# Start-up semaphore credits of the graph-convolution pass on the Vector engine

A Trainium2 kernel in raw Bass, reviewed for correctness before it was run.

## The reference

~~~python
import numpy as np
import jax
import jax.numpy as jnp
def _softmax(x, axis=-1):
    return jax.nn.softmax(x, axis=axis)
def _gelu(x):
    return jax.nn.gelu(x, approximate=True)
def _silu(x):
    return jax.nn.silu(x)
def _sigmoid(x):
    return jax.nn.sigmoid(x)
def _layernorm(x, axis=-1, eps=1e-05):
    m = jnp.mean(x, axis=axis, keepdims=True)
    v = jnp.var(x, axis=axis, keepdims=True)
    return (x - m) / jnp.sqrt(v + eps)
def _scatter_add(tgt, idx, src, axis=0):
    return tgt.at[idx].add(src)
def _segment_sum(src, seg, n):
    return jax.ops.segment_sum(src, seg, n)
kernel_name = 'mk_gnn_resnorm_d2_gnn_r8_24be26'
def setup_inputs(seed: int=0):
    np.random.seed(seed)
    _w = jnp.asarray
    def _rec_inputs():
        import jax
        import jax.numpy as jnp
        _gk = jax.random.key(seed)
        x = -0.000202 + 1 * jax.random.normal(jax.random.fold_in(_gk, 1), (12500, 64), jnp.float32)
        _s = jax.random.randint(jax.random.fold_in(_gk, 2), (100000,), 0, 12500, jnp.int32)
        _d = jax.random.randint(jax.random.fold_in(_gk, 3), (100000,), 0, 12500, jnp.int32)
        _loop = jnp.arange(12500, dtype=jnp.int32)
        src = jnp.concatenate([_s, _d, _loop])
        dst = jnp.concatenate([_d, _s, _loop])
        _o = jnp.argsort(dst, stable=True)
        src = src[_o]
        dst = dst[_o]
        edge_attr_16 = -5.3897e-05 + 0.999841 * jax.random.normal(jax.random.fold_in(_gk, 11), (212500, 16), jnp.float32)
        return (x, src, dst, edge_attr_16)
    x, src, dst, edge_attr_16 = _rec_inputs()
    def _L0_gnn_setup():
        import jax, jax.numpy as jnp
        import numpy as np
        N, E, D, ED, H, O = (12500, 200000, 64, 16, 64, 64)
        key = jax.random.key(seed)
        ks = jax.random.split(key, 8)
        fan_in = 2 * D + ED
        s = 1.0 / np.sqrt(fan_in)
        return {'x': jax.random.normal(ks[0], (N, D), dtype=jnp.float32), 'edge_attr': jax.random.normal(ks[1], (E, ED), dtype=jnp.float32), 'edge_index': jax.random.randint(ks[2], (2, E), 0, N, dtype=jnp.int32), 'W1': jax.random.normal(ks[3], (fan_in, H), dtype=jnp.float32) * s, 'b1': jnp.zeros((H,), dtype=jnp.float32), 'W2': jax.random.normal(ks[4], (2 * H + ED, H), dtype=jnp.float32) * s, 'b2': jnp.zeros((H,), dtype=jnp.float32), 'W3': jax.random.normal(ks[5], (2 * H + ED, O), dtype=jnp.float32) * s, 'b3': jnp.zeros((O,), dtype=jnp.float32)}
    _L0_gnn_all = _L0_gnn_setup()
    _L0_gnn_in = {k: v for k, v in _L0_gnn_all.items() if k in ('W1', 'b1', 'W2', 'b2', 'W3', 'b3')}
    del _L0_gnn_all
    def _L1_gnn_setup():
        import jax, jax.numpy as jnp
        import numpy as np
        N, E, F, FE, L = (6250, 100000, 64, 16, 2)
        AVG_DEG_LOG = float(np.log(17.0))
        EPS_STD = 1e-05
        EPS_BN = 1e-05
        def _pna_layer(x, src, dst, edge_attr, We, be, Wp, bp, Wo, bo, Wl, bl, g, b):
            n = x.shape[0]
            e = edge_attr @ We.T + be
            m = jnp.concatenate([x[dst], x[src], e], axis=-1) @ Wp.T + bp
            ones = jnp.ones((m.shape[0],), x.dtype)
            cnt = jax.ops.segment_sum(ones, dst, n)
            ssum = jax.ops.segment_sum(m, dst, n)
            denom = jnp.maximum(cnt, 1.0)[:, None]
            mean = ssum / denom
            mean_sq = jax.ops.segment_sum(m * m, dst, n) / denom
            std = jnp.sqrt(jnp.maximum(mean_sq - mean * mean, 0.0) + EPS_STD)
            mn = jax.ops.segment_min(m, dst, n)
            mn = jnp.where(jnp.isfinite(mn), mn, 0.0)
            mx = jax.ops.segment_max(m, dst, n)
            mx = jnp.where(jnp.isfinite(mx), mx, 0.0)
            agg = jnp.concatenate([mean, mn, mx, std, ssum], axis=-1)
            deg = jnp.maximum(cnt, 1.0)[:, None]
            amp = jnp.log(deg + 1.0) / AVG_DEG_LOG
            att = AVG_DEG_LOG / jnp.log(deg + 1.0)
            out = jnp.concatenate([agg, agg * amp, agg * att], axis=-1)
            out = jnp.concatenate([x, out], axis=-1) @ Wo.T + bo
            out = out @ Wl.T + bl
            mu = out.mean(axis=0)
            var = out.var(axis=0)
            out = (out - mu) / jnp.sqrt(var + EPS_BN) * g + b
            return jax.nn.relu(out)
        key = jax.random.key(seed)
        ks = jax.random.split(key, 13)
        s = 0.05
        return {'x': jax.random.normal(ks[0], (N, F), jnp.float32), 'edge_index': jax.random.randint(ks[1], (2, E), 0, N, dtype=jnp.int32), 'edge_attr': jax.random.normal(ks[2], (E, FE), jnp.float32), 'W_edge': s * jax.random.normal(ks[3], (L, F, FE), jnp.float32), 'b_edge': s * jax.random.normal(ks[4], (L, F), jnp.float32), 'W_pre': s * jax.random.normal(ks[5], (L, F, 3 * F), jnp.float32), 'b_pre': s * jax.random.normal(ks[6], (L, F), jnp.float32), 'W_post': s * jax.random.normal(ks[7], (L, F, 16 * F), jnp.float32), 'b_post': s * jax.random.normal(ks[8], (L, F), jnp.float32), 'W_lin': s * jax.random.normal(ks[9], (L, F, F), jnp.float32), 'b_lin': s * jax.random.normal(ks[10], (L, F), jnp.float32), 'bn_gamma': jnp.ones((L, F), jnp.float32), 'bn_beta': jnp.zeros((L, F), jnp.float32)}
    _L1_gnn_all = _L1_gnn_setup()
    _L1_gnn_in = {k: v for k, v in _L1_gnn_all.items() if k in ('W_edge', 'b_edge', 'W_pre', 'b_pre', 'W_post', 'b_post', 'W_lin', 'b_lin', 'bn_gamma', 'bn_beta')}
    del _L1_gnn_all
    return {'x': x, 'src': src, 'dst': dst, 'edge_attr_16': edge_attr_16, 'L0_gnn_W1': _L0_gnn_in['W1'], 'L0_gnn_b1': _L0_gnn_in['b1'], 'L0_gnn_W2': _L0_gnn_in['W2'], 'L0_gnn_b2': _L0_gnn_in['b2'], 'L0_gnn_W3': _L0_gnn_in['W3'], 'L0_gnn_b3': _L0_gnn_in['b3'], 'L1_gnn_W_edge': _L1_gnn_in['W_edge'], 'L1_gnn_b_edge': _L1_gnn_in['b_edge'], 'L1_gnn_W_pre': _L1_gnn_in['W_pre'], 'L1_gnn_b_pre': _L1_gnn_in['b_pre'], 'L1_gnn_W_post': _L1_gnn_in['W_post'], 'L1_gnn_b_post': _L1_gnn_in['b_post'], 'L1_gnn_W_lin': _L1_gnn_in['W_lin'], 'L1_gnn_b_lin': _L1_gnn_in['b_lin'], 'L1_gnn_bn_gamma': _L1_gnn_in['bn_gamma'], 'L1_gnn_bn_beta': _L1_gnn_in['bn_beta']}
def reference(x, src, dst, edge_attr_16, L0_gnn_W1, L0_gnn_b1, L0_gnn_W2, L0_gnn_b2, L0_gnn_W3, L0_gnn_b3, L1_gnn_W_edge, L1_gnn_b_edge, L1_gnn_W_pre, L1_gnn_b_pre, L1_gnn_W_post, L1_gnn_b_post, L1_gnn_W_lin, L1_gnn_b_lin, L1_gnn_bn_gamma, L1_gnn_bn_beta):
    import jax
    import jax.numpy as jnp
    def _L0_gnn_ref(x, edge_attr, edge_index, W1, b1, W2, b2, W3, b3):
        import jax, jax.numpy as jnp
        import numpy as np
        N, E, D, ED, H, O = (12500, 200000, 64, 16, 64, 64)
        src = edge_index[0]
        dst = edge_index[1]
        n_nodes = x.shape[0]
        def conv(h, W, b):
            m = jnp.concatenate([h[dst], h[src], edge_attr], axis=1) @ W + b
            return jax.ops.segment_sum(m, dst, num_segments=n_nodes)
        h = jax.nn.relu(conv(x, W1, b1))
        h = jax.nn.relu(conv(h, W2, b2))
        return conv(h, W3, b3)
    def _L1_gnn_ref(x, edge_index, edge_attr, W_edge, b_edge, W_pre, b_pre, W_post, b_post, W_lin, b_lin, bn_gamma, bn_beta):
        import jax, jax.numpy as jnp
        import numpy as np
        N, E, F, FE, L = (6250, 100000, 64, 16, 2)
        AVG_DEG_LOG = float(np.log(17.0))
        EPS_STD = 1e-05
        EPS_BN = 1e-05
        def _pna_layer(x, src, dst, edge_attr, We, be, Wp, bp, Wo, bo, Wl, bl, g, b):
            n = x.shape[0]
            e = edge_attr @ We.T + be
            m = jnp.concatenate([x[dst], x[src], e], axis=-1) @ Wp.T + bp
            ones = jnp.ones((m.shape[0],), x.dtype)
            cnt = jax.ops.segment_sum(ones, dst, n)
            ssum = jax.ops.segment_sum(m, dst, n)
            denom = jnp.maximum(cnt, 1.0)[:, None]
            mean = ssum / denom
            mean_sq = jax.ops.segment_sum(m * m, dst, n) / denom
            std = jnp.sqrt(jnp.maximum(mean_sq - mean * mean, 0.0) + EPS_STD)
            mn = jax.ops.segment_min(m, dst, n)
            mn = jnp.where(jnp.isfinite(mn), mn, 0.0)
            mx = jax.ops.segment_max(m, dst, n)
            mx = jnp.where(jnp.isfinite(mx), mx, 0.0)
            agg = jnp.concatenate([mean, mn, mx, std, ssum], axis=-1)
            deg = jnp.maximum(cnt, 1.0)[:, None]
            amp = jnp.log(deg + 1.0) / AVG_DEG_LOG
            att = AVG_DEG_LOG / jnp.log(deg + 1.0)
            out = jnp.concatenate([agg, agg * amp, agg * att], axis=-1)
            out = jnp.concatenate([x, out], axis=-1) @ Wo.T + bo
            out = out @ Wl.T + bl
            mu = out.mean(axis=0)
            var = out.var(axis=0)
            out = (out - mu) / jnp.sqrt(var + EPS_BN) * g + b
            return jax.nn.relu(out)
        src, dst = (edge_index[0], edge_index[1])
        for l in range(L):
            x = _pna_layer(x, src, dst, edge_attr, W_edge[l], b_edge[l], W_pre[l], b_pre[l], W_post[l], b_post[l], W_lin[l], b_lin[l], bn_gamma[l], bn_beta[l])
        return x
    edge_index = jnp.stack([src, dst])
    x = _layernorm(x + _L0_gnn_ref(x, edge_attr_16, edge_index, L0_gnn_W1, L0_gnn_b1, L0_gnn_W2, L0_gnn_b2, L0_gnn_W3, L0_gnn_b3), axis=-1)
    x = _layernorm(x + _L1_gnn_ref(x, edge_index, edge_attr_16, L1_gnn_W_edge, L1_gnn_b_edge, L1_gnn_W_pre, L1_gnn_b_pre, L1_gnn_W_post, L1_gnn_b_post, L1_gnn_W_lin, L1_gnn_b_lin, L1_gnn_bn_gamma, L1_gnn_bn_beta), axis=-1)
    return x
_drawn_inputs = setup_inputs
def setup_inputs(seed=0):
    import zlib
    import numpy as np
    out = dict(_drawn_inputs(seed))
    spreads = {'L0_gnn_b1': (0.0, 0.1),
     'L0_gnn_b2': (0.0, 0.537),
     'L0_gnn_b3': (0.0, 0.8),
     'L1_gnn_bn_gamma': (1.0, 0.2),
     'L1_gnn_bn_beta': (0.0, 0.1)}
    factors = {'L1_gnn_b_edge': 4.025, 'L1_gnn_b_post': 8.0, 'L1_gnn_b_lin': 8.0}
    for name, (base, spread) in spreads.items():
        noise = np.random.default_rng([zlib.crc32(name.encode()), seed]).standard_normal(out[name].shape)
        drawn = base * np.exp(spread * noise) if base else spread * noise
        out[name] = jnp.asarray(drawn.astype(out[name].dtype))
    for name, factor in factors.items():
        out[name] = (out[name] * factor).astype(out[name].dtype)
    return out
~~~

## The kernel before

This version failed with a data race:

~~~text
RaceCondition: Single-core race (core 0)
WRITE(scratch_6) without proper synchronization with prior op WRITE(scratch_6) which is DVE instruction #129, but this WRITE is only synchronized with DVE instructions through #109.
Prior Instruction I-3746 : DVE Memset out=[dt.float32@scratch_6_set:[[20, 1], [1, 1]]] mode=Const constant=0  update:S[s_by_feature_6]++1
Current Instruction I-3748 : DVE Memset out=[dt.float32@scratch_6_set:[[20, 1], [1, 1]]] mode=Const constant=0  update:S[s_by_feature_6]++1
~~~

Parts that the change does not touch are left out, as marked.

~~~python
from contextlib import ExitStack
import numpy as np
import concourse.bass as bass
from concourse import mybir
F32 = mybir.dt.float32
I32 = mybir.dt.int32
I16 = mybir.dt.int16
BF16 = mybir.dt.bfloat16
F16 = mybir.dt.float16
ALU = mybir.AluOpType
ACT = mybir.ActivationFunctionType
AX_X = mybir.AxisListType.X
N, E, D, FE = 12500, 212500, 64, 16
P = 128
G = 8
GE = G * P
SLOTS = 4
NG = -(-E // (GE * SLOTS)) * SLOTS
EP = NG * GE
CH = 512
NCH = -(-N // CH)
NP = NCH * CH
assert N + P <= NP
B = CH // P
BLOCKS = -(-N // P)
QUAD = 4
QUADS = NP // P // QUAD
HB = QUADS * QUAD
TURNS = NG // SLOTS
KC = D + 3 * FE + 1
GC = 11
KINDS = "EPEP"
TURN = len(KINDS)
POS_P = [p for p in range(TURN) if KINDS[p] == "P"]
POS_E = [p for p in range(TURN) if KINDS[p] == "E"]
OF_E = slice(POS_E[0], None, 2)
OF_P = slice(POS_P[0], None, 2)
NQ = len(POS_E)
KT = 38
NGC = TURN * KT
NE = NQ * KT
GEC = GC * P
COLS = NGC * GC
SRC_COLS = COLS + TURN * GC
EA_COLS = COLS + 2 * GC
assert COLS * P >= E and COLS * P >= EP
WIN = 11
HI_A = 46
HI_B = BLOCKS - 2 * HI_A
SUB_B = 6
WX = 4
PARTS = 3 * D
RESET = -float(2.0 ** 127)
EPS_LN = 1e-5
EPS_STD = 1e-5
EPS_BN = 1e-5
AVG_LOG = float(np.log(17.0))
LAYERS = 2
def gate(eng):
    eng.nop(nofuse=True)
class Chip:
# ... lines 62 to 64 left out
    def scope(self, ctx):
# ... lines 66 to 68 left out
        sb = lambda name, shape, dt=F32: ctx.enter_context(nc.sbuf_tensor(name + tag, shape, dt))
        ps = lambda name, shape, dt=F32: ctx.enter_context(nc.psum_tensor(name + tag, shape, dt))
        sems = []
        def sem(name):
            sems.append(nc.alloc_semaphore(name + tag))
# ... lines 74 to 167 left out
def prepare(chip, x_pad, src_cols, dst_pad, dst_cols, heads, col_ends, col_heads, firsts, slot_heads, flags, parts,
            kept, weights):
    nc = chip.nc
    LINE = EP // P
    PIECE = 20
    PIECES = HB // PIECE
    with ExitStack() as ctx:
# ... lines 175 to 228 left out
        s_start = sem("s_start")
        s_kept = sem("s_kept")
        s_x = [sem(f"s_x{i}") for i in (0, 1)]
        s_high = sem("s_high")
# ... lines 233 to 245 left out
        def _(sp):
# ... lines 247 to 270 left out
            for rows_of_it, tile in ((kept.ends, pna_ends), (kept.regs, pna_regs)):
                sp.dma_start(rows_of_it, tile[:, :, :]).then_inc(s_kept, 16)
            count = 32
            for layer, w in enumerate(ws):
                sp.wait_ge(steps[layer].s_done, 1)
                sp.wait_ge(steps[layer].s_one, 2)
                for rows_of_it, tile in zip(kept.weights[layer], w.tiles):
                    sp.dma_start(rows_of_it, tile.ap()).then_inc(s_kept, 16)
                    count += 16
            sp.wait_ge(s_kept, count)
            sp.wait_ge(s_flags, 16)
            sp.wait_ge(s_parts, 16 * PIECES)
# ... lines 283 to 528 left out
def conv_pass(chip, layer, table, src_cols, ea_cols, W, bias, out_rows, counted, degree_rows=None):
# ... lines 530 to 533 left out
    H = len(hots)
    nth = {pos: n for n, pos in enumerate(hots)}
    M = KC if first else D
    WINDOWS, BASE = (0 if first else 2), 4
    EM = NQ * GC
    SPLIT = 2 * HI_A * WIN
    BANK = HI_A * WIN
    EA = 3 * FE + 1
    WIDE = PARTS + EA + 1 if first else PARTS
    with ExitStack() as ctx:
# ... lines 544 to 565 left out
        wsum = sb("wsum", [KC, D + 1])
        scratch = sb("scratch", [1, 20])
        far = sb("far", [P, 6, GC])
        near = sb("near", [P, GC])
# ... lines 570 to 584 left out
        s_hot = sem("s_hot")
        s_part = sem("s_part")
        s_by_place = sem("s_by_place")
        s_by_feature = sem("s_by_feature")
        s_added = sem("s_added")
        s_hot_x = sem("s_hot_x")
# ... lines 591 to 601 left out
        s_adj_end = sem("s_adj_end")
        s_kept = sem("s_kept")
        s_load = [sem(f"s_load{i}") for i in (0, 1)]
        s_z = sem("s_z")
        s_zs = sem("s_zs")
# ... lines 607 to 648 left out
        def _(sp):
# ... lines 650 to 658 left out
            def keep(k, q):
# ... lines 660 to 663 left out
                sp.dma_start(counted[bass.ds(k * NQ + q, 1)].rearrange("a p n -> (a p) n"),
                             adj[:, q % 2, :, :].rearrange("p h n -> p (h n)")).then_inc(s_kept, 16)
            def bring(k, q):
                sp.wait_ge(s_z, k * NQ + (q + 1))
                gate(sp)
                sp.dma_start(adj[:, q % 2, :, :].rearrange("p h n -> p (h n)"),
                             counted[bass.ds(k * NQ + q, 1)].rearrange("a p n -> (a p) n")).then_inc(s_load[q % 2], 16)
            def further(k, pos, m, x):
                sp.wait_ge(s_added_x, x)
# ... lines 673 to 695 left out
            if first:
                sp.wait_ge(s_kept, 32 + 16 * NE)
        @block.gpsimd
        def _(pool):
# ... lines 700 to 708 left out
            with pool.Fori(0, KT) as k:
                for p, pos in enumerate(POS_P):
                    pool.wait_ge(s_idx[p], k + 1)
                    pool.wait_ge(s_part, k * H + (nth[pos] + 1))
                    gate(pool)
                    for j in range(GC):
# ... lines 715 to 719 left out
        def _(pe):
# ... lines 721 to 782 left out
            def turn(k, pos):
# ... lines 784 to 788 left out
                gate(pe)
                by_feature(n).then_inc(s_by_feature, 1)
            def by_window(k, pos, slot):
                n = nth[pos]
# ... lines 793 to 796 left out
                gate(pe)
                products(pos, slot).then_inc(s_part, 1)
            def dense(k, q, count=True, between=None):
                for i in range(GC):
# ... lines 801 to 820 left out
                    if i == 0 and not first:
                        pe.wait_ge(s_load[(q + 1) % 2], k * (16 * NQ) + 16 * ((q + 1) // 2 + 1 - q % 2))
                        gate(pe)
                    for hi in range(i * BLOCKS // GC, (i + 1) * BLOCKS // GC):
# ... lines 825 to 892 left out
        def _(act):
# ... lines 894 to 903 left out
            def evacuate(k, q):
                act.wait_ge(s_kept, k * (16 * NQ) + (16 * q + 16))
                for i in range(GC):
                    m = q * GC + i
# ... lines 908 to 911 left out
            def copy_places(k, pos):
                n = nth[pos]
                act.wait_ge(s_part, k * H + (H + n + 1))
                act.wait_ge(s_by_feature, k * H + (n + 1))
                gate(act)
                cols = slice(0, WIDE) if pos in POS_P else slice(PARTS, PARTS + EA)
# ... lines 918 to 929 left out
                  .then_inc(s_far_adj, 1)
                act.wait_ge(s_far_z, x)
                nc.scalar.copy(zs[0:WX, :], p_z[0:WX, 0:PARTS]).then_inc(s_far_zs, 1)
            def stage(n):
                act.wait_ge(s_sums, n + 1)
                gate(act)
                nc.scalar.copy(sums[:, :], acc[0:KC, bass.ds(n * (QUAD * P), QUAD * P)]).then_inc(s_sums_in, 1)
                act.wait_ge(s_turned, n + 1)
                nc.scalar.copy(h_t[:, :], p_z[0:D, 0:QUAD * P]).then_inc(s_h_t, 1)
                act.wait_ge(s_sums, n + 2)
                act.wait_ge(s_conv, n + 1)
                nc.scalar.copy(part_s[:, :, :].rearrange("p b f -> p (b f)"), p_part[:, 0:QUAD * (D + 1)])\
                  .then_inc(s_part_s, 1)
            def nodes(k):
                def summed():
                    act.wait_ge(s_added, k * H + 1)
                    act.wait_ge(s_dense_added, k * NQ + 2)
                finished_quads(chip, act, k - 1, stage, summed)
            further_windows_of(act, further)
            far_turns(act, far)
            with act.Fori(0, KT) as k:
                for pos in range(TURN):
                    if pos in POS_P:
                        p = POS_P.index(pos)
                        act.wait_ge(s_row[p], k * (16 * GC) + 16 * GC)
                        gate(act)
                        nc.scalar.copy(idx[:, p, :], chip.src[:, bass.ds(k * (TURN * GC) + (TURN + pos) * GC, GC)])\
                          .then_inc(s_idx[p], 1)
                        copy_places(k, pos)
                        if pos == POS_P[-1]:
                            nodes(k)
                    else:
                        q = POS_E.index(pos)
                        if first:
                            copy_places(k, pos)
                            evacuate(k, q)
                        copy_z(k, q)
            copy_z(KT, 0)
            nodes(KT)
        @block.vector
        def _(v):
            def place_of(k, n):
                return k * TURN + (hots[n] + 2) if n < H else k * TURN + (TURN + hots[n - H] + 2)
            def build_hot(k, n):
                places = chip.place[:, bass.ds(place_of(k, n), 1), :].rearrange("p a j -> p (a j)")
                return v.tensor_tensor(hot[:, n % 2], chip.ramp16[:, :].unsqueeze(1).broadcast_to([P, GC, P]),
                                       places.unsqueeze(2).broadcast_to([P, GC, P]), ALU.is_equal)
            def build_beyond(m):
                for j in range(GC):
                    ins = v.tensor_scalar(rare_hot[:, j, :], chip.ramp16[:, :], near[:, j:j + 1],
                                          chip.shifts[:, bass.ds(m, 1)], ALU.subtract, ALU.is_equal)
                return ins
            def split_in_three(of, to, s, count):
                part = lambda m: to[:, :, m * FE:(m + 1) * FE]
                v.tensor_copy(part(0), of).then_inc(s, 1)
                v.wait_ge(s, count + 1)
                v.tensor_tensor(of, of, part(0), ALU.subtract).then_inc(s, 1)
                v.wait_ge(s, count + 2)
                v.tensor_copy(part(1), of).then_inc(s, 1)
                v.wait_ge(s, count + 3)
                v.tensor_tensor(part(2), of, part(1), ALU.subtract).then_inc(s, 1)
            def split_ea(k, n):
                b, pos = n % 2, hots[n % H]
                to = data[:, POS_P.index(pos), :, PARTS:] if pos in POS_P else dense_ea
                v.wait_ge(s_ea[b], k * (16 * TURN // 2) + 16 * (n // 2 + 1))
                split_in_three(ea[:, b], to, s_ea_step, k * (4 * TURN) + 4 * n)
            def prepare_hot(k, n, begun=True):
                if begun:
                    v.wait_ge(s_part, k * H + (H + n - 1))
                if first:
                    split_ea(k, n)
                build_hot(k, n).then_inc(s_hot, 1)
            def window(base, n, width=P):
                at = v.snap((base + n * width).with_bounds(min_val=0, max_val=NP - P))
                return bass.ds(at, P)
            def finish(k, pos):
                n = nth[pos]
                base = v.value_load(chip.cregs[0:1, BASE, bass.ds(k * TURN + (pos + 1), 1)], min_val=0, max_val=N)
                rows, at = (slice(0, M), M) if pos in POS_P else (slice(D, KC), EA)
                to = acc[rows, window(base, 0)]
                v.wait_ge(s_by_feature, k * H + (n + 2))
                v.wait_ge(s_added, k * H + (n + 1))
                v.wait_ge(s_dense_added, k * NQ + (dense_before(pos + 1) + 1))
                v.tensor_tensor(to, to, p_node[0:at, 2 * P:3 * P], ALU.add).then_inc(s_added, 1)
            def further(k, pos, m, x):
                rows, at = (slice(0, M), M) if pos in POS_P else (slice(D, KC), EA)
                base = v.value_load(chip.cregs[0:1, BASE, bass.ds(k * TURN + (pos + 1), 1)], min_val=0, max_val=N)
                to = acc[rows, window(base, m)]
                if first:
                    v.wait_ge(s_ea_x, x * 16)
                    split_in_three(rare_ea[:, :, :], rare_data[:, :, PARTS:], s_ea_step_x, x * 4 - 4)
                v.tensor_copy(near[:, :].unsqueeze(1), chip.place[:, bass.ds(k * TURN + (pos + 2), 1), :]).then_inc(s_near, 1)
                v.wait_ge(s_near, x)
                if first:
                    v.wait_ge(s_ea_step_x, x * 4)
                build_beyond(m).then_inc(s_hot_x, 1)
                v.wait_ge(s_part_x, x)
                v.tensor_tensor(to, to, p_part[0:at, 0:P], ALU.add).then_inc(s_added_x, 1)
                v.wait_ge(s_added_x, x + 1)
            def pair(k, q, i):
                m = q * GC + i
                if i == 0:
                    at = bass.ds(k * NQ + (q + 1), 1)
                    gate(v)
                    digits = chip.lo[:, at, :].rearrange("p a j -> p (a j)")
                    v.tensor_copy(code[:, q % 2, :].unsqueeze(1), chip.code[:, at, :]).then_inc(s_code, 1)
                    v.tensor_tensor(low_hot[:, q % 2], chip.ramp16[:, :].unsqueeze(1).broadcast_to([P, GC, P]),
                                    digits.unsqueeze(2).broadcast_to([P, GC, P]), ALU.is_equal)
                    v.wait_ge(s_code, k * NQ + (q + 1))
                v.wait_ge(s_count, k * EM + (m + 1))
                v.tensor_scalar(high_hot[:, m % 2, :], chip.iota16[:, :], code[:, q % 2, i:i + 1], None, ALU.is_equal)\
                 .then_inc(s_pair, 1)
            def evacuate_end(k, q, part):
                i, n = (0, SUB_B) if part == 0 else (SUB_B, GC - SUB_B)
                v.wait_ge(s_count, k * EM + (q * GC + i + n + 2))
                if part == 0:
                    v.wait_ge(s_kept, k * (16 * NQ) + (16 * q + 16))
                to = adj[:, q % 2, 2 * HI_A:, i * WIN:(i + n) * WIN].rearrange("p h (s w) -> p s h w", w=WIN)
                v.tensor_copy(to, p_end[:, 0:n * HI_B * WIN].rearrange("p (s h w) -> p s h w", s=n, w=WIN))\
                 .then_inc(s_adj_end, 1)
            def place_slots(k, q):
                v.tensor_scalar(to_window[:, :], chip.ramp[:, :], chip.slots[:, bass.ds(k * NQ + q, 1)], None,
                                ALU.is_equal).then_inc(s_to_window, 1)
            def finish_dense(k, q, added):
                base = v.value_load(chip.eregs[0:1, 2, bass.ds(k * NQ + q, 1)], min_val=0, max_val=N)
                to = lambda m: acc[0:D, window(base, m, WX)]
                v.wait_ge(s_dense, k * NQ + (q + 1))
                v.wait_ge(s_added, added)
                v.wait_ge(s_dense_added, k * NQ + (q + 1))
                v.tensor_tensor(to(0), to(0), p_node[0:D, 0:P], ALU.add).then_inc(s_dense_added, 1)
            def far_windows(k, q, m, x):
                entry = k * NQ + (q + 1)
                base = v.value_load(chip.eregs[0:1, 2, bass.ds(entry, 1)], min_val=0, max_val=N)
                to = acc[0:D, window(base, m - 1, WX)]
                col = lambda n: far[:, n, :]
                step = lambda n: v.wait_ge(s_far, x * 6 + (n - 6))
                gate(v)
                v.tensor_scalar(col(0).unsqueeze(1), chip.place[:, bass.ds(k * TURN + (POS_E[q] + 2), 1), :],
                                chip.shifts[:, bass.ds((m - 1) >> 5, 1)],
                                chip.near_shifts[:, bass.ds((m - 1) & 31, 1)], ALU.add, ALU.add).then_inc(s_far, 1)
                v.tensor_scalar(col(1).unsqueeze(1), chip.code[:, bass.ds(entry, 1), :], -float(WX),
                                float(1 - WX), ALU.mult, ALU.add)
                v.tensor_copy(col(5).unsqueeze(1), chip.lo[:, bass.ds(entry, 1), :])
                step(1)
                v.tensor_scalar(col(2), col(0), 0.0, None, ALU.is_ge).then_inc(s_far, 1)
                step(2)
                v.scalar_tensor_tensor(out=col(2), in0=col(0), scalar=float(WX), in1=col(2),
                                       op0=ALU.is_lt, op1=ALU.mult).then_inc(s_far, 1)
                v.tensor_tensor(col(3), col(1), col(0), ALU.add).then_inc(s_far, 1)
                step(4)
                v.tensor_tensor(col(4), col(3), col(2), ALU.mult).then_inc(s_far, 1)
                step(5)
                v.tensor_scalar(col(4), col(4), -1.0, None, ALU.add).then_inc(s_far, 1)
                step(6)
                for i in range(GC):
                    if i:
                        v.wait_ge(s_far_count, x * GC + (i - GC))
                    v.tensor_scalar(far_low[:, :], chip.ramp16[:, :], far[:, 5, i:i + 1], None, ALU.is_equal)
                    v.tensor_scalar(far_high, chip.iota16[:, 0:BLOCKS * WX], far[:, 4, i:i + 1], None,
                                    ALU.is_equal).then_inc(s_far_pair, 1)
                v.wait_ge(s_far_dense, x)
                v.tensor_tensor(to, to, p_node[0:D, 0:P], ALU.add).then_inc(s_far_added, 1)
                v.wait_ge(s_far_added, x + 1)
            def rows(n):
                to = out[:, bass.ds((n & 1) * QUAD, QUAD), :]
                part = lambda m: out[:, bass.ds((n & 1) * QUAD, QUAD), m * D:(m + 1) * D]
                own = p_node[:, 0:QUAD * D].rearrange("p (b f) -> p b f", b=QUAD)
                v.wait_ge(s_part_s, n + 2)
                v.wait_ge(s_own, n + 1)
                v.wait_ge(s_h, n)
                v.tensor_tensor(conv[:, :, :], own, part_s[:, :, D:D + 1].broadcast_to([P, QUAD, D]), ALU.mult)\
                 .then_inc(s_step, 1)
                v.wait_ge(s_out, n * 16 + 16)
                if last:
                    v.wait_ge(s_step, n + 1)
                    gate(v)
                    v.tensor_tensor(to, conv[:, :, :], part_s[:, :, 0:D], ALU.add).then_inc(s_conv, 1)
                    v.wait_ge(s_conv, n + 2)
                    v.memset(scratch[:, 0:1], 0.0).then_inc(s_h, 1)
                    return
                v.wait_ge(s_step, n * 4 + 1)
                v.tensor_tensor(conv[:, :, :], conv[:, :, :], part_s[:, :, 0:D], ALU.add).then_inc(s_conv, 1)
                v.wait_ge(s_conv, n + 2)
                gate(v)
                v.tensor_scalar(part(0), conv[:, :, :], 0.0, None, ALU.max).then_inc(s_step, 1)
                v.wait_ge(s_step, n * 4 + 2)
                gate(v)
                v.scalar_tensor_tensor(out=conv[:, :, :], in0=conv[:, :, :], scalar=0.0, in1=part(0),
                                       op0=ALU.max, op1=ALU.subtract).then_inc(s_step, 1)
                v.wait_ge(s_step, n * 4 + 3)
                gate(v)
                v.tensor_copy(part(1), conv[:, :, :]).then_inc(s_step, 1)
                v.wait_ge(s_step, n * 4 + 4)
                gate(v)
                v.tensor_tensor(part(2), conv[:, :, :], part(1), ALU.subtract).then_inc(s_h, 1)
            def nodes(k):
                finished_quads(chip, v, k - 1, rows)
                v.memset(scratch[:, 1:2], 0.0).then_inc(s_nodes, 1)
            begun = ((s_hot, H), (s_count, 2), (s_adj, 2), (s_adj_end, 1), (s_dense_added, 1), (s_added_x, 1),
                     (s_far_added, 1), (s_sums, 1), (s_part_s, 1), (s_conv, 1), (s_out, 32), (s_nodes, 1), (s_z, 1),
                     (s_kept, 32), (s_load[1], 16))
            for n, (s, count) in enumerate(begun):
                v.memset(scratch[:, n + 2:n + 3], 0.0).then_inc(s, count)
            if first:
                v.memset(data[:, :, :, WIDE - 2:], 1.0)
                v.memset(dense_ea[:, :, EA - 1:EA], 1.0)
                v.memset(adj[:, 1], 0.0)
                v.memset(adj[:, 0, :, GC * WIN:], 0.0)
            v.memset(scratch[:, 0:1], 0.0).then_inc(s_by_feature, 1)
            v.memset(by_place[:, :], 0.0).then_inc(s_by_place, 1)
            v.memset(scratch[:, 0:1], 0.0).then_inc(s_by_feature, 1)
            for n in (0, 1):
                prepare_hot(0, n, False)
            if first:
                for i in (0, 1):
                    pair(0, 0, i)
            v.memset(acc[0:M, :], 0.0).then_inc(s_added, 1)
            v.wait_ge(s_added, 1)
            if degrees:
                degrees.vector(v)
            further_windows_of(v, further)
            far_turns(v, far_windows)
            with v.Fori(0, KT) as k:
                for pos in range(TURN):
                    if pos in POS_P:
                        if first:
                            for i in (0, 1):
                                pair(k, (pos + 1) // 2, i)
                        prepare_hot(k, nth[pos] + 2)
                        for q in done_with(pos):
                            finish_dense(k, q, k * H + (nth[pos] + 1))
                        if pos == POS_P[-1]:
                            nodes(k)
                            finish(k, pos)
                    else:
                        q = POS_E.index(pos)
                        if pos - 1 in POS_P:
                            finish(k, pos - 1)
                        if first:
                            prepare_hot(k, nth[pos] + 2)
                            for i in range(2, GC):
                                pair(k, q, i)
                                if i == 3:
                                    finish(k, pos)
                                    place_slots(k, q)
                                if i == SUB_B:
                                    evacuate_end(k, q, 0)
                            evacuate_end(k, q, 1)
                        else:
                            place_slots(k, q)
            place_slots(KT, 0)
            finish_dense(KT, 0, KT * H + 1)
            nodes(KT)
def pipeline(eng, *stages):
    deep = max(lag for lag, _ in stages)
    start = deep + 2
    pairs = (NCH - start) // 2
    def turn(t):
        for lag, body in stages:
            if 0 <= t - lag < NCH:
                body(t - lag, (t - lag) % 2, (t - lag) // 2)
    for t in range(start):
        turn(t)
    with eng.Fori(0, pairs) as k:
        for t in (start, start + 1):
            for lag, body in stages:
                c = t - lag
                body(k * 2 + c, c % 2, k + c // 2)
    for t in range(start + 2 * pairs, NCH + deep):
        turn(t)
def reused(eng, sem, c):
    if not isinstance(c, int):
        eng.wait_ge(sem, c - 1)
    elif c >= 2:
        eng.wait_ge(sem, c - 1)
def stored(eng, sem, c, n):
    if not isinstance(c, int) or c >= 2:
        eng.wait_ge(sem, n * 16)
def spread(row, c, parts):
    return row[bass.ds(c * CH, CH)].rearrange("(a n) -> a n", a=1).broadcast_to([parts, CH])
def final_count(i):
    return 16 * ((NCH + 1 - i) // 2)
def rows_of(t, c):
    return t[bass.ds(c * CH, CH), :].rearrange("(b p) f -> p b f", p=P)
def residual_norm(chip, a, b_rows, out_rows, w=None, q_rows=None, a_rows=None):
    nc = chip.nc
    PIECES = 5
    W = NP // P // PIECES
    with ExitStack() as ctx:
        sb, ps, sem = chip.scope(ctx)
        b = sb("b", [P, PIECES * W, D])
        sq = sb("sq", [P, 2, W, D])
        mean = sb("mean", [P, PIECES, W])
        var = sb("var", [P, PIECES, W])
        sd = sb("sd", [P, PIECES, W])
        rsd = sb("rsd", [P, PIECES, W])
        eps = sb("eps", [P, 1])
        x_in = sb("x_in", [P, 2, B, D])
        x_t = sb("x_t", [D, 2, CH])
        q_stage = sb("q_stage", [P, 2, B, D])
        p_x = ps("p_x", [D, 2, CH])
        p_q = ps("p_q", [P, 2, CH])
        s_in = sem("s_in")
        s_turn = sem("s_turn")
        s_xt = sem("s_xt")
        s_q = sem("s_q")
        s_stage = sem("s_stage")
        s_q_out = [sem(f"s_q_out{i}") for i in (0, 1)]
        s_a = [sem(f"s_a{n}") for n in range(PIECES)]
        s_v = sem("s_v")
        s_sd = sem("s_sd")
        s_center = sem("s_center")
        s_sq = sem("s_sq")
        s_rsd = sem("s_rsd")
        s_var = sem("s_var")
        s_norm = sem("s_norm")
        s_out = sem("s_out")
        block = ctx.enter_context(nc.Block())
        view = lambda t, n: t[n * W * P:(n + 1) * W * P, :].rearrange("(c p) f -> p c f", p=P)
        piece = lambda t, n: t[:, n * W:(n + 1) * W, :]
        @block.sync
        def _(sp):
            for n in range(PIECES):
                sp.dma_start(piece(b, n), view(b_rows, n)).then_inc(s_a[n], 16)
                if a_rows is not None:
                    sp.dma_start(piece(a, n), view(a_rows, n)).then_inc(s_a[n], 16)
            for n in range(PIECES):
                sp.wait_ge(s_norm, n + 1)
                sp.dma_start(view(out_rows, n), piece(b, n)).then_inc(s_out, 16)
            if w:
                def store(c, i, n):
                    sp.wait_ge(s_stage, c + 1)
                    gate(sp)
                    sp.dma_start(rows_of(q_rows, c), q_stage[:, i]).then_inc(s_q_out[i], 16)
                pipeline(sp, (0, store))
                for i in (0, 1):
                    sp.wait_ge(s_q_out[i], final_count(i))
            sp.wait_ge(s_out, 16 * PIECES)
        @block.gpsimd
        def _(pool):
            def load(c, i, n):
                reused(pool, s_turn, c)
                gate(pool)
                pool.tensor_copy(x_in[:, i], b[:, bass.ds(c * B, B), :]).then_inc(s_in, 1)
            for m in range(PIECES):
                pool.wait_ge(s_rsd, m + 1)
                r3 = rsd[:, m, :].unsqueeze(2).broadcast_to([P, W, D])
                pool.tensor_tensor(piece(b, m), piece(a, m), r3, ALU.mult).then_inc(s_norm, 1)
            if w:
                pool.wait_ge(s_norm, PIECES)
                pipeline(pool, (0, load))
        @block.tensor
        def _(pe):
            def turn(c, i, n):
                pe.wait_ge(s_in, c + 1)
                reused(pe, s_xt, c)
                gate(pe)
                for m in range(B):
                    t = pe.transpose(p_x[:, i, m * P:(m + 1) * P], x_in[:, i, m, :], chip.ident[:, :])
                t.then_inc(s_turn, 1)
            def multiply(c, i, n):
                pe.wait_ge(s_xt, c + 1)
                reused(pe, s_stage, c)
                gate(pe)
                for m in range(B):
                    t = pe.matmul(p_q[:, i, m * D:(m + 1) * D], x_t[:, i, m * P:(m + 1) * P],
                                  w.source[:, :], start=True, stop=True)
                t.then_inc(s_q, 1)
            if w:
                pipeline(pe, (0, turn), (1, multiply))
        @block.scalar
        def _(act):
            for n in range(PIECES + 1):
                if n < PIECES:
                    act.wait_ge(s_center, n + 1)
                    if n >= 2:
                        act.wait_ge(s_var, n - 1)
                    nc.scalar.activation(sq[:, n % 2], piece(a, n), ACT.Square).then_inc(s_sq, 1)
                if n:
                    act.wait_ge(s_var, n)
                    nc.scalar.activation(sd[:, n - 1, :], var[:, n - 1, :], ACT.Sqrt, bias=eps[:, 0:1],
                                         scale=1.0 / D).then_inc(s_sd, 1)
            def copy_x(c, i, n):
                act.wait_ge(s_turn, c + 1)
                reused(act, s_q, c)
                nc.scalar.copy(x_t[:, i, :], p_x[:, i, :]).then_inc(s_xt, 1)
            def to_rows(c, i, n):
                act.wait_ge(s_q, c + 1)
                stored(act, s_q_out[i], c, n)
                nc.scalar.copy(q_stage[:, i, :, :],
                               p_q[:, i, 0:B * D].rearrange("p (b f) -> p b f", b=B)).then_inc(s_stage, 1)
            if w:
                pipeline(act, (0, copy_x), (2, to_rows))
        @block.vector
        def _(v):
            steps = [0]
            def then(ins):
                steps[0] += 1
                ins.then_inc(s_v, 1)
                v.wait_ge(s_v, steps[0])
            then(v.memset(eps[:, :], EPS_LN))
            def center(n):
                v.wait_ge(s_a[n], 16 if a_rows is None else 32)
                x = piece(a, n)
                then(v.tensor_tensor(x, x, piece(b, n), ALU.add))
                then(v.tensor_reduce(mean[:, n, :], x, AX_X, ALU.add))
                then(v.tensor_scalar(mean[:, n, :], mean[:, n, :], 1.0 / D, None, ALU.mult))
                m3 = mean[:, n, :].unsqueeze(2).broadcast_to([P, W, D])
                v.tensor_tensor(x, x, m3, ALU.subtract).then_inc(s_center, 1)
            def variance(n):
                v.wait_ge(s_sq, n + 1)
# ... lines 1341 to 1351 left out
def pna_pass(chip, w, q_rows, src_cols, ea_blocks, flags):
    nc = chip.nc
    acc = chip.acc2
    with ExitStack() as ctx:
# ... lines 1356 to 1363 left out
        hot = sb("hot", [P, 2, 2, G, P])
        scratch = sb("scratch", [1, 8])
        near = sb("near", [P, 2 * G])
        p_feat = ps("p_feat", [P, 2, CH])
# ... lines 1368 to 1383 left out
        s_near = sem("s_near")
        s_part = sem("s_part")
        s_added = sem("s_added")
        s_hot_x = sem("s_hot_x")
# ... lines 1388 to 1430 left out
        def _(pe):
# ... lines 1432 to 1455 left out
            def sum_stage(e, slot, turn=None):
# ... lines 1457 to 1465 left out
                gate(pe)
                maxima(0, par).then_inc(s_part, 1)
                def more(n, x):
                    pe.wait_ge(s_hot_x, x)
# ... lines 1470 to 1517 left out
        def _(v):
# ... lines 1519 to 1527 left out
            def finish(e, par):
                base = load_entry(chip, v, 2, e, 0, N)
                v.wait_ge(s_part, e + 1)
                v.wait_ge(s_added, e + 1)
                add(base, 0, 0).then_inc(s_added, 1)
# ... lines 1533 to 1553 left out
            for n, (s, count) in enumerate(((s_t, SLOTS), (s_bcopy, 1), (s_added_x, 1))):
                v.memset(scratch[:, n:n + 1], 0.0).then_inc(s, count)
            v.memset(t3[:, SLOTS - 1], 0.0)
            v.memset(hot[:, 1], 0.0).then_inc(s_hot, 1)
            v.memset(scratch[:, 7:8], 0.0).then_inc(s_ready, 1)
            v.memset(run[:, 1, :], 0.0).then_inc(s_run, 1)
            v.memset(acc[:, :, :], 0.0).then_inc(s_added, 1)
# ... lines 1561 to 1719 left out
def batch_norm(chip, w, out_rows=None, out_chip=None, next_w=None, q_rows=None):
    nc = chip.nc
    x = chip.acc2[0:D, 0, 0:N]
    HALF = N // 2
# ... lines 1724 to 1830 left out
def load_shared(chip, ws, kept):
    nc = chip.nc
    with ExitStack() as ctx:
        sb, ps, sem = chip.scope(ctx)
        s_kept = sem("s_kept")
        block = ctx.enter_context(nc.Block())
        @block.sync
        def _(sp):
            count = 0
            for w, held in zip(ws, kept.weights):
                for tile, rows in zip(w.tiles, held):
                    sp.dma_start(tile.ap(), rows).then_inc(s_kept, 16)
                    count += 16
            for tile, rows in ((chip.ends, kept.ends), (chip.regs, kept.regs)):
                sp.dma_start(tile[:, :, :], rows).then_inc(s_kept, 16)
                count += 16
            sp.wait_ge(s_kept, count)
class Kept:
    def __init__(self, nc):
        held = lambda name, shape, dt=F32: nc.dram_tensor(name, shape, dt, kind="Internal").ap()
# ... lines 1851 to 1857 left out
def gnn(nc, x_pad, src_cols, dst_pad, dst_cols, heads, col_ends, col_heads, firsts, slot_heads, ea_cols, ea_blocks,
        W1, b1, W2, b2, W3, b3, We, be, Wp, bp, Wo, bo, Wl, bl, bn_g, bn_b, out):
    chip = Chip(nc)
    flags = nc.dram_tensor("flags", [EP], BF16, kind="Internal").ap()
    rows = nc.dram_tensor("node_rows", [5, NP], F32, kind="Internal").ap()
    hs = [nc.dram_tensor(f"h{n}_parts", [HB * P, PARTS], BF16, kind="Internal").ap() for n in range(3)]
    h3 = nc.dram_tensor("h3_rows", [HB * P, D], F32, kind="Internal").ap()
    x1 = nc.dram_tensor("x1_rows", [NP, D], F32, kind="Internal").ap()
    x2 = nc.dram_tensor("x2_rows", [NP, D], F32, kind="Internal").ap()
    q_rows = nc.dram_tensor("q_rows", [NP, D], F32, kind="Internal").ap()
    counted = nc.dram_tensor("counted", [NE, P, BLOCKS * P], BF16, kind="Internal").ap()
# ... lines 1869 to 1916 left out
_NAMES = ["L0_gnn_W1", "L0_gnn_b1", "L0_gnn_W2", "L0_gnn_b2", "L0_gnn_W3", "L0_gnn_b3",
          "L1_gnn_W_edge", "L1_gnn_b_edge", "L1_gnn_W_pre", "L1_gnn_b_pre", "L1_gnn_W_post",
          "L1_gnn_b_post", "L1_gnn_W_lin", "L1_gnn_b_lin", "L1_gnn_bn_gamma", "L1_gnn_bn_beta"]
def kernel(**inputs):
# ... lines 1921 to 1955 left out
    for name, a in arrays_in.items():
        arrays[f"in_{name}"] = a
        args.append(nc.dram_tensor(f"in_{name}", a.shape, _mybir.dt.from_np(a.dtype), kind="ExternalInput").ap())
    args.append(nc.dram_tensor("out_0", (NP, D), _mybir.dt.float32, kind="ExternalOutput").ap())
# ... lines 1960 to 1963 left out
~~~

## The change

The convolution pass primes its cross-engine semaphores with tiny Vector memsets, so that the waits in the loops can use one formula from the first trip on. The change puts the credit of `s_part` into the `begun` table, with H units and its own scratch element, and leaves `s_by_feature` a single unit. The two memsets that wrote the same scratch element are thereby reduced to one, and each semaphore starts at the value its waits assume.

~~~diff
--- before.py
+++ after.py
@@ -1126,9 +1126,9 @@
                 finished_quads(chip, v, k - 1, rows)
                 v.memset(scratch[:, 1:2], 0.0).then_inc(s_nodes, 1)
             begun = ((s_hot, H), (s_count, 2), (s_adj, 2), (s_adj_end, 1), (s_dense_added, 1), (s_added_x, 1),
                      (s_far_added, 1), (s_sums, 1), (s_part_s, 1), (s_conv, 1), (s_out, 32), (s_nodes, 1), (s_z, 1),
-                     (s_kept, 32), (s_load[1], 16))
+                     (s_kept, 32), (s_load[1], 16), (s_part, H))
             for n, (s, count) in enumerate(begun):
                 v.memset(scratch[:, n + 2:n + 3], 0.0).then_inc(s, count)
             if first:
                 v.memset(data[:, :, :, WIDE - 2:], 1.0)
@@ -1136,9 +1136,8 @@
                 v.memset(adj[:, 1], 0.0)
                 v.memset(adj[:, 0, :, GC * WIN:], 0.0)
             v.memset(scratch[:, 0:1], 0.0).then_inc(s_by_feature, 1)
             v.memset(by_place[:, :], 0.0).then_inc(s_by_place, 1)
-            v.memset(scratch[:, 0:1], 0.0).then_inc(s_by_feature, 1)
             for n in (0, 1):
                 prepare_hot(0, n, False)
             if first:
                 for i in (0, 1):
~~~

## The check

The check is the build for the chip, then a run in the instruction-level simulator with its race detector on. The run must end, and the outputs must be finite and agree with the reference within bounds. The ways it can end:

A. it passes
B. a data race: two accesses to the same memory (SBUF, PSUM or DRAM) that nothing orders, a PSUM bank conflict among them
C. a semaphore race: a wait that different increments can meet, or an increment or clear that is not ordered with a wait and can change what the wait sees
D. deadlock or hang: instructions wait on each other for ever, whether the build finds the cycle, the simulator stops, or the run times out
E. NaN or inf turns up in an output or on the way
F. wrong values: finite, but they differ from the reference by more than the check allows
G. a read of memory that was never written or still holds another tile's data, or an access out of bounds
H. the build refuses the kernel: no space, an operand or instruction that the hardware rules do not allow, or a check of the builder such as low-precision accumulation
I. the chip stops the program with an error

## The review, before the run

**The reported race.** Both offending writes were `v.memset(scratch[:, 0:1], 0.0)` with `s_by_feature`, with no wait between them. One is gone. `begun` now has 16 entries, so its scratch columns are 2 to 17 of `[1, 20]`: in bounds and all different.

Column 1 is written once per `nodes(k)`. The next such write comes after `finish` (for the last one, `finish_dense`) has waited on `s_added`, which a later Vector instruction raised. In the last layer `rows` writes column 0. Before that, `finish(0, 1)` has waited `s_by_feature >= 2`, and later repeats wait `s_h >= n`. Safe.

**`s_by_feature`, start 1.** The PE adds one per `by_feature(n)`.
- `copy_places` waits `k * H + (n + 1)`, which means products 0..n-1 are done and `by_place` is free.
- `finish` waits `k * H + (n + 2)`, which means product n itself is in `p_node`.
- With two credits `finish` could have read `p_node` one product early. One is the right number.

**`s_part`, start H.** The PE adds one per `by_window`.
- Pool waits `k * H + (nth[pos] + 1)`. In the first layer H = 4, so trip 0 needs 2 and 4, which the credit covers. Trip 1 needs 6 and 8, meaning windows (0,1) and (0,3) have been read and `data[:, p]` is free. With H = 2 trip 0 needs 1 and 2.
- `prepare_hot(k, nth + 2)` waits `k * H + H + nth + 1`, so window (k, nth) is done. That frees `hot[:, n % 2]` and also the single `dense_ea`.
- `copy_places` waits `k * H + (H + n + 1)`, so window (k, n) is done.

All three formulas assume a start of H. Without it Pool would wait at trip 0 for a window that needs Pool's own gather.

**Two engines on one semaphore.** The Vector credit must precede the first PE increment. The PE needs `hot`, and `build_hot(...).then_inc(s_hot, 1)` is later in Vector order than all of `begun`. Other semaphores of the table, such as `s_count` and `s_part_s`, use the same pattern.

**`by_place`.** The surviving `s_by_feature` credit comes before the `by_place` memset, so that semaphore alone does not order the first ACT copy after the memset. The copy also waits for `s_part >= H + 1`. That increment follows a PE product built on `hot`, which is written after the memset, so the order holds transitively.

**Other counts.**
- `split_in_three`: bases 0 and 4, then 8 to 20 in trip 0 and 24 at trip 1. Contiguous.
- `pair`: `s_count >= k * EM + m + 1` with start 2 gives two buffers of `high_hot`.
- `evacuate_end`: 8 and 13 for q = 0, meaning 6 and 11 counts done.
- `rows`: `s_out >= 16n + 16` with start 32 gives two buffers of `out`.
- `finish_dense`: `added` is k*4+2 and k*4+4 in the first layer, met by the one and three `finish` calls before it in the trip.
- The ones columns start at `WIDE - 2` = PARTS + 48, where the three 16-wide parts end. No overlap.

**Deadlock.** In the first layer `finish(k, pos)` sits at `i == 3` of the pair loop and now truly waits for `by_feature(k, pos)`. The PE must therefore run that turn inside `dense` before it needs pair 4. The `between` argument suggests that it does, and ACT calls `copy_places` before `evacuate`. Pool's first gathers no longer depend on any PE window.

**Numerics.** No arithmetic changed. The credits write only scratch, and `by_place` is still cleared.

**Least trust.** The PE's placement of `turn` relative to `dense`, and whether any code not shown already credits `s_part`. The earlier run stopped before the loop, so it vouches for none of this. The visible waits on Pool, ACT and Vector all agree with the new starts.

Chances: A 0.71, B 0.09, C 0.03, D 0.09, E 0.01, F 0.04, G 0.01, H 0.01, I 0.01.
Forecast: A.

## The result

The version deadlocked.

~~~text
DeadlockException: Deadlock detected!
simulate(): machine quiescent with 6 timeline(s) still parked — deadlock:
  core 0 I-19346: parked on SemWait { wait: SyncWait { sync_type: semaphore, id: 100, ant_name: Some("s_idx0_7"), wait_mode: sem_ge_reg, wait_value: None, wait_reg: Some("Pool_tmp_5626") }, receive_overhead_ns: 8 }
  core 0 I-19427: parked on DeviceAcquire { device: Engine { engine: Activation, component: WAIT_STAGE }, role: OTHER, parts: DeviceParts { mask: 65535, mode: 0 } }
  core 0 I-19487: parked on SemWait { wait: SyncWait { sync_type: semaphore, id: 108, ant_name: Some("s_part_7"), wait_mode: sem_ge_reg, wait_value: None, wait_reg: Some("DVE_tmp_8116") }, receive_overhead_ns: 11 }
  core 0 I-5312: parked on SemWait { wait: SyncWait { sync_type: semaphore, id: 128, ant_name: Some("s_z_7"), wait_mode: sem_ge_reg, wait_value: None, wait_reg: Some("SP_tmp_5309") }, receive_overhead_ns: 0 }
  core 0 I-6351: parked on SemWait { wait: SyncWait { sync_type: semaphore, id: 127, ant_name: Some("s_load1_7"), wait_mode: sem_ge_reg, wait_value: None, wait_reg: Some("PE_tmp_6348") }, receive_overhead_ns: 12 }
  core 0 I-7319: parked on SemWait { wait: SyncWait { sync_type: semaphore, id: 128, ant_name: Some("s_z_7"), wait_mode: sem_ge_reg, wait_value: None, wait_reg: Some("Activation_tmp_7316") }, receive_overhead_ns: 8 }
  Core 0: PE waits for SP, SP waits for PE.
  The program has branches, so an instruction said to be still to come may never run.
  Core 0: PE is stuck at I-6351 (EventSemaphore, just before kernel.py:825): s_load1_7 (Sem127) is 32 and must be >= 48. SP I-5317 (DMACopy, kernel.py:669) adds 16 on each pass of its loop, and SP is stuck in that loop at I-5312.
  Core 0: SP is stuck at I-5312 (EventSemaphore, just before kernel.py:669): s_z_7 (Sem128) is 3 and must be >= 4. PE I-6449 (Matmult, kernel.py:825) adds 1 on each pass of its loop, and PE is stuck in that loop at I-6351; 2 more instructions would add to it.
  Core 0: PL is stuck at I-19346 (FusedRegOps, just before kernel.py:715): s_idx0_7 (Sem100) is 2 and must be >= 3. ACT I-7326 (TensorCopy, kernel.py:956) adds 1 on each pass of its loop, and ACT is stuck in that loop at I-7319.
  Core 0: ACT is stuck at I-7319 (TensorCopy, kernel.py:922): s_z_7 (Sem128) is 3 and must be >= 4. PE I-6449 (Matmult, kernel.py:825) adds 1 on each pass of its loop, and PE is stuck in that loop at I-6351; 2 more instructions would add to it.
[cut]
~~~

## The repair

A later version passed the same check. Against the failing version:

~~~diff
--- before.py
+++ after.py
@@ -813,19 +813,19 @@
                         for a in range(2):
                             mm = pe.matmul(p_count[:, m % 2, a, 0:BANK], low_hot[:, q % 2, i, :],
                                            high_hot[:, m % 2, a * BANK:(a + 1) * BANK], start=True, stop=True)
                         mm.then_inc(s_count, 1)
                     if i == 0 and first:
                         pe.wait_ge(s_adj, k * EM + (q * GC + 2))
                         pe.wait_ge(s_adj_end, k * (2 * NQ) + (2 * q + 1))
                         gate(pe)
                     if i == 0 and not first:
-                        pe.wait_ge(s_load[(q + 1) % 2], k * (16 * NQ) + 16 * ((q + 1) // 2 + 1 - q % 2))
+                        pe.wait_ge(s_load[(q + 1) % 2], k * (8 * NQ) + 16 * ((q + 1) // 2 + 1 - q % 2))
                         gate(pe)
                     for hi in range(i * BLOCKS // GC, (i + 1) * BLOCKS // GC):
                         mm = pe.matmul(p_z[:, 0:PARTS], adj[:, (q + 1) % 2, hi, :], hs[:, hi, :],
                                        start=(hi == 0), stop=(hi == BLOCKS - 1))
                     if between and i == 1:
                         between()
                 mm.then_inc(s_z, 1)
             def scatter(k, q, added):
                 pe.wait_ge(s_zs, k * NQ + (q + 1))
@@ -1127,18 +1127,19 @@
                 v.memset(scratch[:, 1:2], 0.0).then_inc(s_nodes, 1)
             begun = ((s_hot, H), (s_count, 2), (s_adj, 2), (s_adj_end, 1), (s_dense_added, 1), (s_added_x, 1),
                      (s_far_added, 1), (s_sums, 1), (s_part_s, 1), (s_conv, 1), (s_out, 32), (s_nodes, 1), (s_z, 1),
                      (s_kept, 32), (s_load[1], 16), (s_part, H))
             for n, (s, count) in enumerate(begun):
                 v.memset(scratch[:, n + 2:n + 3], 0.0).then_inc(s, count)
             if first:
                 v.memset(data[:, :, :, WIDE - 2:], 1.0)
                 v.memset(dense_ea[:, :, EA - 1:EA], 1.0)
+                v.memset(rare_data[:, :, WIDE - 2:], 1.0)
                 v.memset(adj[:, 1], 0.0)
                 v.memset(adj[:, 0, :, GC * WIN:], 0.0)
             v.memset(scratch[:, 0:1], 0.0).then_inc(s_by_feature, 1)
             v.memset(by_place[:, :], 0.0).then_inc(s_by_place, 1)
             for n in (0, 1):
                 prepare_hot(0, n, False)
             if first:
                 for i in (0, 1):
                     pair(0, 0, i)
~~~

## Which parts matter

Each of these was run through the same check:

- only the part of the repair at lines 822 to 822 (from `pe.wait_ge(s_load[(q + 1) % 2], k * (16 * NQ) + 16 * ((q + 1) // 2 + 1`) of the failing version: passed the check
- only the part of the repair at lines 1136 to 1136 (from `v.memset(adj[:, 1], 0.0)`) of the failing version: deadlocked, as before

## Why

**The fault.** It lies in `dense` on the PE, in a line that the change does not touch:

`pe.wait_ge(s_load[(q + 1) % 2], k * (16 * NQ) + 16 * ((q + 1) // 2 + 1 - q % 2))`

`KINDS = "EPEP"` gives two E positions, so `NQ` is 2 and the threshold climbs by 32 per trip.

The supply is `bring(k, q)` on SP, whose DMA ends with `.then_inc(s_load[q % 2], 16)`. The two values of q go to two different semaphores, so each climbs by 16 per trip. Demand grows twice as fast as supply.

**Trip 0** passes.
- For q = 0 the PE needs `s_load[1]` >= 16, which the `begun` credit `(s_load[1], 16)` gives.
- For q = 1 it needs `s_load[0]` >= 16. `bring(0, 0)` gives that, after waiting for `s_z` >= 1, which is a credit as well.
- `bring(0, 1)` waits for `s_z` >= 2, which `dense(0, 0)` supplies, and lifts `s_load[1]` to 32.
- The two calls of `dense` leave `s_z` at 1 + 2 = 3.

**Trip 1** closes the circle.
- For q = 0 the PE needs `s_load[1]` >= 32 + 16 = 48 and finds 32, as the tool prints.
- SP's `bring(1, 0)` needs `s_z` >= 3 and can go.
- `bring(1, 1)` needs `s_z` >= 1 * 2 + 2 = 4 and finds 3, as the tool prints.

In PE order the `s_load` wait stands at `i == 0`, ahead of the products and of `mm.then_inc(s_z, 1)` at the end of `dense`. In SP order the `s_z` wait stands ahead of the DMA that raises `s_load`. So the PE in `dense(1, 0)` waits for SP's `bring(1, 1)`, which waits for `dense(1, 0)` to finish.

The other parked engines follow from this. ACT waits for the same `s_z` >= 4. Pool waits for `s_idx0`, which ACT raises. Vector is parked on `s_part`.

**Why it appeared now.** The line runs only under `not first`, and the version before stopped at a race among the opening memsets of scope 6. This deadlock is in scope 7. The change let the run get that far; it did not create the miscount.

**The repair.** `k * (8 * NQ)` makes the stride 16. Line 822 alone passed the check.

It cures the fault and does not merely silence it. The new threshold is 16k + 16:
- On `s_load[1]`, the credit plus `bring(0, 1)` to `bring(k - 1, 1)` make exactly that sum, so from k = 1 on `dense(k, 0)` waits for the load it reads; at k = 0 the credit alone lets it through.
- On `s_load[0]`, `bring(0, 0)` to `bring(k, 0)` make it, so `dense(k, 1)` does too.
- The reverse order also holds. `bring(k, 1)` needs `s_z` >= 2k + 2, which is the credit plus every `dense` up to `dense(k, 0)`, the last reader of that half. `bring(k, 0)` likewise waits for `dense(k - 1, 1)`.

The added `v.memset(rare_data[:, :, WIDE - 2:], 1.0)` has nothing to do with the deadlock: alone it deadlocked as before. It fills the two ones columns of `rare_data`, as the line for `data` does. The version without it passed, so the evidence does not settle whether other inputs need it.

The passing versions keep the `(s_part, H)` credit and the single `s_by_feature` unit.

## On a chip

Yes, it would hang on a chip as well: no instruction can raise `s_load[1]` to 48 before the PE gets past its wait, whatever the timing. This rests on the counts in the code; the Trainium skill's "Debugging Trainium Hangs" lists unsatisfiable semaphore waits among the causes of a kernel hang. No run on a chip is shown.

## The review in hindsight

The review checked the two changed credits, and its reading of them stands: both survive in the versions that passed.

The miss is in "Other counts.", which uses two entries of `begun`, those of `s_count` and `s_out`, and skips `(s_load[1], 16)`. The closing step, "The visible waits on Pool, ACT and Vector all agree with the new starts", leaves out PE and SP, although one wait of each on this pair was printed. Its deadlock paragraph looks at `dense` only "In the first layer", while the `s_load` wait belongs to the later ones.

Three printed lines would have shown it: `KINDS = "EPEP"` makes `NQ` 2, `bring` splits its increments by `s_load[q % 2]`, and the PE's term `k * (16 * NQ)` grows by 32 each trip. At k = 1, q = 0 that is 48 against 16 + 16 until `bring(1, 1)`, whose own printed wait asks for one more `s_z`.

The review also wrote "The earlier run stopped before the loop, so it vouches for none of this". That was right, and it was a reason to count the untouched waits beyond the old stopping point as closely as the changed ones. Letter D got 0.09.

## What to carry to other kernels

When a repair lets a program run past an earlier failure, count the waits in the code that has not yet run, not only those that the change touches. For each wait in a loop, set the growth of its threshold per trip beside the increments that the same semaphore receives per trip. Where increments are split over several semaphores by parity, each gets only its share, so a stride that counts all of them outgrows the supply, here already in the second trip.
